# A change to a kernel

A Trainium2 kernel in Tile for eight cores. Each change is traced through the code before it is run; then its result is given, and at the end why.

## The inputs

From the reference program:

~~~python
kernel_name = 'mk_conv_preact_d2_conv_nchw512_33f758'
~~~

The reference program's inputs, by name, type and shape, before any split over the cores:

~~~text
x: bfloat16 [16, 512, 64, 64]
L0_conv_W: bfloat16 [512, 537]
L0_conv_bias: bfloat16 [512]
L1_conv_w1: bfloat16 [32, 512]
L1_conv_b1: bfloat16 [32]
L1_conv_w2: bfloat16 [512, 32]
L1_conv_b2: bfloat16 [512]
~~~

## The kernel

This version passes the check below.

~~~python
import numpy as np
import ml_dtypes
from concourse import mybir
from concourse.libnrt import get_dma_mask_from_physical, logical_to_physical_core_id
from concourse.libnrt import PhysicalAddress
from contextlib import ExitStack
import concourse.bass as bass
BF = mybir.dt.bfloat16
F32 = mybir.dt.float32
ET = mybir.EngineType
OP = mybir.AluOpType
AF = mybir.ActivationFunctionType
NEG = -3.0e38
Q = 1024
def input_shard_spec():
    return {"x": (("core_a", "core_b", "hbm"), None, None, None)}
def selectors():
    sel = np.zeros((128, 32 * 25 + 103), np.float32)
    for pr in range(2):
        for pc in range(16):
            for di in range(5):
                for dj in range(5):
                    sel[(pr + di) * 20 + pc + dj, (pr * 16 + pc) * 25 + di * 5 + dj] = 1.0
    return sel
def kernel(tc, ins, outs):
    nc = tc.nc
    x, out = ins["x"], outs[0]
    W, bias = ins["L0_conv_W"], ins["L0_conv_bias"]
    w1, b1, w2, b2 = ins["L1_conv_w1"], ins["L1_conv_b1"], ins["L1_conv_w2"], ins["L1_conv_b2"]
    xv = x.rearrange("b (c p) h w -> b c p (h w)", p=128)
    ov = out.rearrange("b (c p) h w -> b c p (h w)", p=128)
    oall = out.rearrange("(s b) (c p) h w -> b c p s (h w)", b=2, p=128)
    sel_h = nc.inline_tensor(selectors().astype(ml_dtypes.bfloat16))
    id_np = np.eye(128, dtype=np.float32)
    id_h = nc.inline_tensor(id_np.astype(ml_dtypes.bfloat16))
    grp_np = np.kron(np.eye(8, dtype=np.float32), np.full((16, 16), 1.0 / 16, np.float32))
    gd_h = nc.inline_tensor(np.concatenate([grp_np, id_np - grp_np], 1) / 4096.0)
    io_h = nc.inline_tensor(np.broadcast_to(np.arange(7, dtype=np.float32), (128, 4, 7)).copy())
    ones_np = np.zeros((128, 224), np.float32)
    ones_np[:25, 96:128] = 1.0
    ones_h = nc.inline_tensor(ones_np.astype(ml_dtypes.bfloat16))
    with ExitStack() as es:
        cst = es.enter_context(tc.sbuf_pool(name="cst", bufs=1))
        big = es.enter_context(tc.sbuf_pool(name="big", bufs=1))
        xp = es.enter_context(tc.sbuf_pool(name="xp", bufs=8))
        wk = es.enter_context(tc.sbuf_pool(name="wk", bufs=2))
        sm = es.enter_context(tc.sbuf_pool(name="sm", bufs=2))
        dr = es.enter_context(tc.tile_pool(name="dr", bufs=8, space=bass.MemoryType.DRAM))
        psA = es.enter_context(tc.psum_pool(name="psA", bufs=4))
        psB = es.enter_context(tc.psum_pool(name="psB", bufs=4))
        fes = ExitStack()
        fx = fes.enter_context(tc.sbuf_pool(name="fx", bufs=1))
        fw = fes.enter_context(tc.sbuf_pool(name="fw", bufs=2))
        def ps(shape=(128, 512), dt=F32):
            return psA.tile(list(shape), dt, name="ps", tag="ps")
        def psb(shape=(128, 512)):
            return psB.tile(list(shape), F32, name="cb", tag="cb")
        xt = {}
        def load_x(b, cs=range(4)):
            for c in cs:
                t = xp.tile([128, 4096], BF, name="xt", tag="xt")
                eng = nc.sync if c % 2 == 0 or b else nc.scalar
                eng.dma_start(out=t[:], in_=xv[b, c])
                xt[b, c] = t
        nc.scalar.preload_act_table_set("natural_log_exp_and_others")
        ident = cst.tile([128, 128], BF, name="ident")
        nc.scalar.dma_start(out=ident[:], in_=id_h[:])
        load_x(0)
        gd = cst.tile([128, 256], F32, name="gd")
        nc.sync.dma_start(out=gd[:], in_=gd_h[:])
        eps6 = cst.tile([128, 1], F32, name="eps6")
        nc.vector.memset(eps6[:], 1e-6)
        eps5 = cst.tile([128, 1], F32, name="eps5")
        nc.vector.memset(eps5[:], 1e-5)
        gt = fx.tile([128, 21760 + 16], BF, name="gt")
        nc.gpsimd.memset(gt[:, 21760:21776], 0.0)
        gf = gt[:, 0:21760]
        g = gf.rearrange("p (c C r w) -> p c C r w", c=4, C=4, r=68)
        nc.gpsimd.memset(g[:, :, :, 0:2, :], 0.0)
        nc.gpsimd.memset(g[:, :, :, 66:68, :], 0.0)
        nc.gpsimd.memset(g[:, :, 0, 2:66, 0:2], 0.0)
        nc.gpsimd.memset(g[:, :, 3, 2:66, 18:20], 0.0)
        P = []
        for k in range(1, 7):
            p_t = big.tile([128, 64, 66], BF, name=f"P{k}")
            nc.gpsimd.memset(p_t[:, :, 0:1], NEG)
            nc.gpsimd.memset(p_t[:, :, 65:66], NEG)
            P.append(p_t)
        HA = big.tile([128, 66, 64], BF, name="HA")
        nc.gpsimd.memset(HA[:, 0:1, :], NEG)
        nc.gpsimd.memset(HA[:, 65:66, :], NEG)
        HB = big.tile([128, 65, 64], BF, name="HB")
        nc.gpsimd.memset(HB[:, 0:1, :], NEG)
        nc.gpsimd.memset(HB[:, 64:65, :], NEG)
        gsn = fx.tile([128, 64, 64], BF, name="gsn")
        nc.gpsimd.memset(gsn[:], 0.0)
        sel = fx.tile([128, 903], BF, name="sel")
        ones = cst.tile([128, 224], BF, name="ones")
        kio = cst.tile([128, 4, 7], F32, name="kio")
        small = cst.tile([128, 8], BF, name="small")
        bb = cst.tile([128, 8], F32, name="bb")
        b1f = cst.tile([32, 1], F32, name="b1f")
        WT = fx.tile([128, 4, 512], BF, name="WT")
        W25 = fx.tile([128, 512], BF, name="W25")
        w1T = cst.tile([128, 4, 32], F32, name="w1T")
        w2T = cst.tile([32, 512], F32, name="w2T")
        def setup():
            nc.sync.dma_start(out=sel[:], in_=sel_h[:])
            wraw = HB[:].rearrange("p a b -> p (a b)")[:, 64:64 + 2148].rearrange("p (o c) -> p o c", o=4)
            nc.sync.dma_start(out=wraw, in_=W.rearrange("(o p) c -> p o c", p=128))
            nc.sync.dma_start(out=ones[:], in_=ones_h[:])
            HAf = HA[:].rearrange("p a b -> p (a b)")
            w1r = HAf[0:32, 64:576]
            nc.sync.dma_start(out=w1r, in_=w1[:, :])
            w2r = HAf[:, 1024:1152].rearrange("p (c e) -> p c e", c=4)
            nc.sync.dma_start(out=w2r, in_=w2.rearrange("(c p) e -> p c e", p=128))
            nc.sync.dma_start(out=kio[:], in_=io_h[:])
            nc.gpsimd.dma_start(out=small[:, 0:4], in_=bias.rearrange("(c p) -> p c", p=128))
            nc.gpsimd.dma_start(out=small[:, 4:8], in_=b2.rearrange("(c p) -> p c", p=128))
            b1r = cst.tile([32, 1], BF, name="b1r")
            nc.gpsimd.dma_start(out=b1r[:], in_=b1.rearrange("(e o) -> e o", o=1))
            nc.gpsimd.tensor_copy(out=bb[:], in_=small[:])
            nc.gpsimd.tensor_copy(out=b1f[:], in_=b1r[:])
            nc.gpsimd.memset(W25[:], 0.0)
            for k in range(4):
                pt = ps((128, 512), BF)
                for o in range(4):
                    nc.tensor.transpose(pt[:, o * 128:(o + 1) * 128], wraw[:, o, k * 128:(k + 1) * 128], ident[:])
                nc.vector.tensor_copy(out=WT[:, k, :], in_=pt[:])
            pt = ps((128, 512), BF)
            for o in range(4):
                nc.tensor.transpose(pt[0:25, o * 128:(o + 1) * 128], wraw[:, o, 512:537], ident[:])
            nc.vector.tensor_copy(out=W25[0:25, :], in_=pt[0:25, :])
            pt = ps((128, 512), BF)
            for k in range(4):
                nc.tensor.transpose(pt[:, k * 32:(k + 1) * 32], w1r[:, k * 128:(k + 1) * 128], ident[0:32, 0:32])
            nc.vector.tensor_copy(out=w1T[:], in_=pt[:, 0:128].rearrange("p (k e) -> p k e", k=4))
            pt = ps((128, 512), BF)
            for k in range(4):
                nc.tensor.transpose(pt[0:32, k * 128:(k + 1) * 128], w2r[:, k, :], ident[:])
            nc.vector.tensor_copy(out=w2T[:], in_=pt[0:32, :])
        def group_stats(sy, sx, want_d, tag):
            pg = ps((128, 12))
            if sx is not None:
                nc.tensor.matmul(pg[:, 0:4], lhsT=gd[:, 0:128], rhs=sx, start=True, stop=False, skip_group_check=True)
                nc.tensor.matmul(pg[:, 8:12], lhsT=gd[:, 128:256], rhs=sx, start=True, stop=False, skip_group_check=True)
                nc.tensor.matmul(pg[:, 0:4], lhsT=gd[:, 0:128], rhs=sy[:, 0:4], start=False, stop=True, skip_group_check=True)
                nc.tensor.matmul(pg[:, 4:8], lhsT=gd[:, 0:128], rhs=sy[:, 4:8], start=True, stop=True, skip_group_check=True)
                nc.tensor.matmul(pg[:, 8:12], lhsT=gd[:, 128:256], rhs=sy[:, 0:4], start=False, stop=True, skip_group_check=True)
            else:
                nc.tensor.matmul(pg[:, 0:8], lhsT=gd[:, 0:128], rhs=sy, start=True, stop=True)
            msq = sm.tile([128, 4], F32, name="msq" + tag)
            nc.scalar.activation(out=msq[:], in_=pg[:, 0:4], func=AF.Square)
            e2e = sm.tile([128, 4], F32, name="e2e" + tag)
            nc.scalar.activation(out=e2e[:], in_=pg[:, 4:8], func=AF.Identity, bias=eps5[:])
            r = sm.tile([128, 4], F32, name="r" + tag)
            for c in range(4):
                nc.scalar.activation(out=r[:, c:c + 1], in_=msq[:, c:c + 1], func=AF.Ln, scale=-1.0, bias=e2e[:, c:c + 1])
            nc.scalar.activation(out=r[:], in_=r[:], func=AF.Exp, scale=-0.5)
            return pg, r
        SX, gst = {}, {}
        def stats(b):
            SX[b] = sm.tile([128, 8], F32, name="SX")
            sx = SX[b]
            def pe_sum(src, dst):
                p1 = ps()
                for i in range(8):
                    nc.tensor.matmul(p1[:], lhsT=ident[:], rhs=src(i), start=(i == 0), stop=(i == 7))
                nc.scalar.activation(out=p1[:], in_=p1[:], func=AF.Copy, accum_out=dst)
            for c in range(4):
                xc = xt[b, c]
                if b == 1 or c < 2:
                    st = sm.tile([128, 8, 6], F32, name="st")
                    me = sm.tile([128, 2], F32, name="me")
                    for i in range(8):
                        nc.vector.bn_stats(out=st[:, i, :], in_=xc[:, i * 512:(i + 1) * 512])
                    nc.vector.bn_aggr(out=me[:], in_=st[:].rearrange("p a b -> p (a b)"))
                    nc.vector.tensor_scalar(out=sx[:, c:c + 1], in0=me[:, 0:1], scalar1=4096.0, scalar2=None, op0=OP.mult)
                    sq1 = sm.tile([128, 1], F32, name="sq1")
                    nc.vector.scalar_tensor_tensor(out=sq1[:], in0=me[:, 0:1], scalar=me[:, 0:1], in1=me[:, 1:2], op0=OP.mult, op1=OP.add)
                    nc.vector.tensor_scalar(out=sx[:, 4 + c:5 + c], in0=sq1[:], scalar1=4096.0, scalar2=None, op0=OP.mult)
                    continue
                pe_sum(lambda i: xc[:, i * 512:(i + 1) * 512], sx[:, c:c + 1])
                if c == 3:
                    for hh in range(2):
                        x2 = xc[:, hh * 2048:(hh + 1) * 2048].rearrange("p (h w) -> p h w", h=32)
                        nc.vector.tensor_tensor(out=P[4][:, hh * 32:hh * 32 + 32, 1:65], in0=x2, in1=x2, op=OP.mult)
                    pe_sum(lambda i: P[4][:, 8 * i:8 * i + 8, 1:65], sx[:, 4 + c:5 + c])
                else:
                    nc.scalar.activation(out=P[3][:, :, 1:65], in_=xc[:].rearrange("p (h w) -> p h w", h=64), func=AF.Square, accum_out=sx[:, 4 + c:5 + c])
            pg, r = group_stats(sx[:], None, False, "a")
            m = sm.tile([128, 4], F32, name="m")
            nb = sm.tile([128, 4], F32, name="nb")
            nc.vector.tensor_copy(out=m[:], in_=pg[:, 0:4])
            nc.vector.scalar_tensor_tensor(out=nb[:], in0=m[:], scalar=-1.0, in1=r[:], op0=OP.mult, op1=OP.mult)
            gst[b] = (m, r, nb)
        def front(b, mid=lambda: None):
            m, r, nb = gst[b]
            for C in range(4):
                lo, hi = max(0, 16 * C - 2), min(64, 16 * C + 18)
                o0 = lo - (16 * C - 2)
                for c in range(4):
                    x3 = xt[b, c][:].rearrange("p (h w) -> p h w", h=64)
                    if c == 3 or (b == 1 and c == 2):
                        nc.scalar.activation(out=g[:, c, C, 2:66, o0:o0 + hi - lo], in_=x3[:, :, lo:hi], func=AF.Identity,
                                             bias=nb[:, c:c + 1], scale=r[:, c:c + 1])
                        continue
                    nc.vector.tensor_scalar(out=g[:, c, C, 2:66, o0:o0 + hi - lo], in0=x3[:, :, lo:hi],
                                            scalar1=m[:, c:c + 1], scalar2=r[:, c:c + 1], op0=OP.subtract, op1=OP.mult)
            gview = gsn[:].rearrange("p (R pr) (C pc) -> p pr pc C R", pr=2, pc=16)
            for h in range(2):
                if b == 0:
                    T = P[1 + h][:, 0:32, 1:65].rearrange("p r (t q) -> p r t q", t=2)
                else:
                    T = fw.tile([128, 32, 2, 32], BF, name="T", bufs=1)[:]
                for j in range(4):
                    pt = psb() if b == 0 else ps()
                    for i in range(16):
                        n = j * 16 + i
                        C, R = 2 * h + n // 32, n % 32
                        for c in range(4):
                            o0 = ((c * 4 + C) * 68 + 2 * R) * 20
                            nc.tensor.matmul(pt[:, i * 32:(i + 1) * 32], lhsT=gt[:, o0:o0 + 128],
                                             rhs=g[:, c, C, 2 * R + 2:2 * R + 4, 2:18], start=(c == 0), stop=(c == 3))
                    cp = nc.vector.tensor_copy if b == 0 else nc.scalar.copy
                    cp(out=T[:, j * 8:(j + 1) * 8], in_=pt[:].rearrange("p (a t q) -> p a t q", a=8, t=2))
                for jj in range(2):
                    pn = psb() if b == 0 else ps()
                    phs = []
                    for i2 in range(2):
                        j = jj * 2 + i2
                        ph = psA.tile([128, 8, 64], F32, name="ph", tag="ps")
                        phs.append(ph)
                        for i in range(8):
                            o0 = (j * 8 + i) * 25
                            nc.tensor.matmul(ph[:, i, :], lhsT=sel[:, o0:o0 + 128], rhs=T[:, :, :, j * 8 + i], start=True, stop=True)
                        sq = fw.tile([128, 512], BF, name="sq")
                        nc.scalar.activation(out=sq[:], in_=ph[:].rearrange("p a b -> p (a b)"), func=AF.Square)
                        nc.tensor.matmul(pn[:], lhsT=ones[:, 96 - 32 * i2:224 - 32 * i2], rhs=sq[:], start=(i2 == 0), stop=(i2 == 1))
                    nrm = fw.tile([128, 512], F32, name="nrm", bufs=1)
                    nc.scalar.activation(out=pn[:], in_=pn[:], func=AF.Ln, bias=eps6[:])
                    nc.scalar.activation(out=nrm[:], in_=pn[:], func=AF.Exp, scale=-0.5)
                    for i2 in range(2):
                        j = jj * 2 + i2
                        nc.vector.tensor_tensor(out=gview[0:32, j // 2, 8 * (j % 2):8 * (j % 2) + 8, 2 * h:2 * h + 2, :],
                                                in0=phs[i2][0:32].rearrange("p a (C R) -> p a C R", C=2),
                                                in1=nrm[32 * i2:32 * i2 + 32].rearrange("p (a C R) -> p a C R", a=8, C=2), op=OP.mult)
            a1 = sm.tile([128, 4, 8], F32, name="a1")
            a2 = sm.tile([128, 4, 4], F32, name="a2")
            sy = sm.tile([128, 8], F32, name="sy")
            for o in range(4):
                osl = slice(o * 128, (o + 1) * 128)
                y = xt[b, o]
                for t in range(8):
                    v = fw.tile([128, 512], BF, name="v", bufs=3)
                    pm = ps()
                    for k in range(4):
                        nc.tensor.matmul(pm[:], lhsT=WT[:, k, osl], rhs=g[:, k, :, 2 + 8 * t:10 + 8 * t, 2:18].rearrange("p C r c -> p r C c"), start=(k == 0), stop=False)
                    nc.tensor.matmul(pm[:], lhsT=W25[:, osl], rhs=gsn[:, 8 * t:8 * t + 8, :], start=False, stop=True)
                    nc.scalar.activation(out=v[:], in_=pm[:], func=AF.Relu, bias=bb[:, o:o + 1], accum_out=a1[:, o, t:t + 1])
                    ysl = y[:, t * 512:(t + 1) * 512]
                    nc.vector.tensor_tensor(out=ysl, in0=ysl, in1=v[:], op=OP.add)
                    if t % 2:
                        i = t // 2
                        jk = fw.tile([128, 1024], BF, name="T", bufs=1)
                        nc.scalar.activation(out=jk[:], in_=y[:, i * 1024:(i + 1) * 1024], func=AF.Square, accum_out=a2[:, o, i:i + 1])
                jk8 = sm.tile([128, 8], F32, name="jk8")
                nc.scalar.activation(out=jk8[:], in_=a1[:, o, :], func=AF.Copy, accum_out=sy[:, o:o + 1])
                jk8 = sm.tile([128, 8], F32, name="jk8")
                nc.scalar.activation(out=jk8[:, 0:4], in_=a2[:, o, :], func=AF.Copy, accum_out=sy[:, 4 + o:5 + o])
            mid()
            pg, r2 = group_stats(sy[:], SX[b][:, 0:4], True, "b")
            gap = sm.tile([128, 4], F32, name="gap")
            for c in range(4):
                nc.scalar.activation(out=gap[:, c:c + 1], in_=pg[:, 8 + c:9 + c], func=AF.Copy, scale=r2[:, c:c + 1])
            ph1 = ps((32, 1))
            for c in range(4):
                nc.tensor.matmul(ph1[:], lhsT=w1T[:, c, :], rhs=gap[:, c:c + 1], start=(c == 0), stop=(c == 3))
            hm = sm.tile([32, 1], F32, name="hm")
            nc.scalar.activation(out=hm[:], in_=ph1[:], func=AF.Relu, bias=b1f[:])
            ph2 = ps((128, 4))
            for c in range(4):
                nc.tensor.matmul(ph2[:, c:c + 1], lhsT=w2T[:, c * 128:(c + 1) * 128], rhs=hm[:], start=True, stop=True)
            s = sm.tile([128, 4], F32, name="s")
            nc.vector.tensor_tensor(out=s[:], in0=ph2[:], in1=bb[:, 4:8], op=OP.add)
            nc.vector.tensor_scalar(out=s[:], in0=s[:], scalar1=0.0, scalar2=None, op0=OP.max)
            qf = sm.tile([128, 4], F32, name="qf")
            ge = sm.tile([128, 4, 5], F32, name="ge")
            nc.vector.tensor_tensor(out=ge[:], in0=s[:].rearrange("p (c o) -> p c o", o=1).broadcast_to([128, 4, 5]), in1=kio[:, :, 1:6], op=OP.is_ge)
            nc.vector.tensor_reduce(out=qf[:], in_=ge[:], op=OP.add, axis=mybir.AxisListType.X)
            q1 = sm.tile([128, 4], F32, name="q1")
            nc.vector.tensor_scalar(out=q1[:], in0=qf[:], scalar1=1.0, scalar2=None, op0=OP.add)
            fb = sm.tile([128, 4], F32, name="fb")
            fs = sm.tile([128, 4], F32, name="fs")
            nc.vector.tensor_tensor(out=fb[:], in0=s[:], in1=qf[:], op=OP.subtract)
            nc.vector.tensor_tensor(out=fb[:], in0=fb[:], in1=r2[:], op=OP.mult)
            nc.vector.tensor_tensor(out=fs[:], in0=q1[:], in1=s[:], op=OP.subtract)
            nc.vector.tensor_tensor(out=fs[:], in0=fs[:], in1=r2[:], op=OP.mult)
            e1 = sm.tile([128, 4, 7], F32, name="e1")
            e2 = sm.tile([128, 4, 7], F32, name="e2")
            def bc(a):
                return a[:].rearrange("p (c o) -> p c o", o=1).broadcast_to([128, 4, 7])
            nc.vector.tensor_tensor(out=e1[:], in0=kio[:], in1=bc(qf), op=OP.is_equal)
            nc.vector.tensor_tensor(out=e1[:], in0=e1[:], in1=bc(fs), op=OP.mult)
            nc.vector.tensor_tensor(out=e2[:], in0=kio[:], in1=bc(q1), op=OP.is_equal)
            nc.vector.tensor_tensor(out=e2[:], in0=e2[:], in1=bc(fb), op=OP.mult)
            nc.vector.tensor_tensor(out=e1[:], in0=e1[:], in1=e2[:], op=OP.add)
            nc.vector.tensor_scalar(out=fb[:], in0=r2[:], scalar1=1.0, scalar2=None, op0=OP.add)
            nc.vector.tensor_tensor(out=e1[:, :, 0], in0=e1[:, :, 0], in1=fb[:], op=OP.add)
            cc_ = sm.tile([128, 4], F32, name="cc_")
            nc.vector.scalar_tensor_tensor(out=cc_[:], in0=pg[:, 0:4], scalar=-2.0, in1=r2[:], op0=OP.mult, op1=OP.mult)
            return e1, cc_
        def pools(b, c, coef, cc_):
            y = xt[b, c]
            y3 = y[:].rearrange("p (h w) -> p h w", h=64)
            tt = nc.vector.tensor_tensor
            MX = OP.max
            M = HB[:, 1:64, :].rearrange("p a b -> p (a b)").rearrange("p (h w) -> p h w", h=64)
            tt(out=M, in0=y3[:, :, 0:63], in1=y3[:, :, 1:64], op=MX)
            tt(out=HA[:, 1:65, 1:63], in0=M[:, :, 0:62], in1=M[:, :, 1:63], op=MX)
            nc.vector.tensor_copy(out=HA[:, 1:65, 0:64:63], in_=M[:, :, 0:63:62])
            tt(out=HB[:, 1:64, :], in0=HA[:, 1:64, :], in1=HA[:, 2:65, :], op=MX)
            tt(out=P[0][:, :, 1:65], in0=HB[:, 0:64, :], in1=HB[:, 1:65, :], op=MX)
            for k in range(1, 6):
                tt(out=HA[:, 1:65, :], in0=P[k - 1][:, :, 0:64], in1=P[k - 1][:, :, 2:66], op=MX)
                tt(out=P[k][:, :, 1:65], in0=HA[:, 0:64, :], in1=HA[:, 2:66, :], op=MX)
            with tc.high_priority():
                dg = wk.tile([128, 7, 128], BF, name="dg", bufs=1)
                for k in range(7):
                    nc.scalar.activation(out=dg[:, k, :], in_=ident[:], func=AF.Copy, scale=coef[:, c, k:k + 1])
                for half in range(2):
                    pm = [psb() for _ in range(4)]
                    order = [0, 1, 2, 3, 4, 5, 6] if half == 0 else [6, 0, 1, 2, 3, 4, 5]
                    for k in order:
                        for i in range(4):
                            t = half * 4 + i
                            rhs = y[:, t * 512:(t + 1) * 512] if k == 0 else P[k - 1][:, 8 * t:8 * t + 8, 1:65]
                            nc.tensor.matmul(pm[i][:], lhsT=dg[:, k, :], rhs=rhs, start=(k == order[0]), stop=(k == order[-1]))
                    for i in range(4):
                        t = half * 4 + i
                        nc.scalar.activation(out=y[:, t * 512:(t + 1) * 512], in_=pm[i][:], func=AF.Identity, bias=cc_[:, c:c + 1])
        def send(b, c, lp, Q):
            y = xt[b, c]
            for q in range(4096 // Q):
                sl = slice(q * Q, (q + 1) * Q)
                if lp is dr:
                    lt = dr.tile([7, 128, Q], BF, name="dland")
                    slot = lambda i: lt[i]
                    src = lt[:, :, :].rearrange("s p q -> p s q")
                else:
                    lt = lp.tile([128, 7, Q], BF, name="land")
                    slot = lambda i: lt[:, i]
                    src = lt[:]
                with tc.collective(replica_groups=[list(range(8))], shared_outs=[lt[:]], sems=1, alternate_barrier_sems=True) as cc:
                    (recv,) = cc.sems
                    for arm in tc.SwitchCoreId([ET.Pool, ET.SP], n=128):
                        r = arm.logical % 8
                        root = arm.logical - r
                        rp = PhysicalAddress.from_phys(logical_to_physical_core_id(root))
                        if r == 0:
                            n = 0
                            for s in range(1, 8):
                                sp = logical_to_physical_core_id(root + s)
                                n += bin(get_dma_mask_from_physical(sp, arm.pa.phys)).count("1")
                            cc.wait_entry_barrier(synchronizes=[lt[:]])
                            cc.wait_inc(recv, n, acquire=[lt[:]])
                            nc.sync.dma_start(out=ov[b, c, :, sl], in_=y[:, sl])
                            nc.sync.dma_start(out=oall[b, c, :, 1:, sl], in_=src)
                        else:
                            cc.remote_dma(
                                slot(r - 1), y[:, sl], remote_sem=recv, pid=rp.pnc, routing_id=rp.rid,
                                dma_engine_mask=get_dma_mask_from_physical(arm.pa.phys, rp.phys),
                            )
        stats(0)
        setup()
        load_x(1)
        coef0 = front(0, lambda: stats(1))
        pools(0, 0, *coef0)
        coef1 = front(1)
        send(0, 0, dr, 2048)
        for c in range(1, 4):
            pools(0, c, *coef0)
            send(0, c, dr, 2048)
        fes.close()
        lp = es.enter_context(tc.sbuf_pool(name="lp", bufs=4))
        for c in range(4):
            pools(1, c, *coef1)
            send(1, c, lp, 1024)
~~~

## The check

Each version is built for the chip and then run in the instruction-level simulator with its race detector on. The run must end, and the outputs must be finite and agree with the reference within bounds. A version can fail by a data race, a semaphore race, a deadlock, NaN or inf, wrong values, a read of memory that it has not written, or a refusal by the build. The simulator fills memory that was never written with NaN and refuses most reads of bytes that still belong to an earlier tile. Tile gives a tile its slot at its first write; tiles of one tag take their slots in the order in which the code first writes them, while other ready work may be reordered; a deadlock over slots is found when the kernel is built.

## Change 1, to the kernel above

~~~diff
--- before.py
+++ after.py
@@ -68,6 +68,8 @@
         load_x(0)
         gd = cst.tile([128, 256], F32, name="gd")
         nc.sync.dma_start(out=gd[:], in_=gd_h[:])
+        negid = cst.tile([128, 128], BF, name="negid")
+        nc.scalar.mul(out=negid[:], in_=ident[:], mul=-1.0)
         eps6 = cst.tile([128, 1], F32, name="eps6")
         nc.vector.memset(eps6[:], 1e-6)
         eps5 = cst.tile([128, 1], F32, name="eps5")
@@ -82,10 +84,19 @@
         nc.gpsimd.memset(g[:, :, 3, 2:66, 18:20], 0.0)
         P = []
         for k in range(1, 7):
-            p_t = big.tile([128, 64, 66], BF, name=f"P{k}")
-            nc.gpsimd.memset(p_t[:, :, 0:1], NEG)
-            nc.gpsimd.memset(p_t[:, :, 65:66], NEG)
-            P.append(p_t)
+            wd = 68 if k == 4 else 66
+            fl = big.tile([128, 64 * 68 if k in (4, 6) else 64 * 66], BF, name=f"P{k}")
+            full = fl[:, 0:64 * wd].rearrange("p (h w) -> p h w", w=wd)
+            ed = (wd - 64) // 2
+            if k < 6:
+                nc.gpsimd.memset(full[:, :, 0:ed], NEG)
+                nc.gpsimd.memset(full[:, :, 64 + ed:wd], NEG)
+            P.append((full, ed, fl))
+        def pin(k, r0, r1, dc=0):
+            full, ed, _ = P[k - 1]
+            return full[:, r0:r1, ed + dc:ed + dc + 64]
+        A5 = P[4][2][:, 0:66 * 64].rearrange("p (h w) -> p h w", w=64)
+        A6 = P[5][2][:, 0:68 * 64].rearrange("p (h w) -> p h w", w=64)
         HA = big.tile([128, 66, 64], BF, name="HA")
         nc.gpsimd.memset(HA[:, 0:1, :], NEG)
         nc.gpsimd.memset(HA[:, 65:66, :], NEG)
@@ -169,7 +180,7 @@
                 nc.scalar.activation(out=p1[:], in_=p1[:], func=AF.Copy, accum_out=dst)
             for c in range(4):
                 xc = xt[b, c]
-                if b == 1 or c < 2:
+                if c < 2:
                     st = sm.tile([128, 8, 6], F32, name="st")
                     me = sm.tile([128, 2], F32, name="me")
                     for i in range(8):
@@ -181,13 +192,18 @@
                     nc.vector.tensor_scalar(out=sx[:, 4 + c:5 + c], in0=sq1[:], scalar1=4096.0, scalar2=None, op0=OP.mult)
                     continue
                 pe_sum(lambda i: xc[:, i * 512:(i + 1) * 512], sx[:, c:c + 1])
-                if c == 3:
+                if b == 0 and c == 3:
                     for hh in range(2):
                         x2 = xc[:, hh * 2048:(hh + 1) * 2048].rearrange("p (h w) -> p h w", h=32)
-                        nc.vector.tensor_tensor(out=P[4][:, hh * 32:hh * 32 + 32, 1:65], in0=x2, in1=x2, op=OP.mult)
-                    pe_sum(lambda i: P[4][:, 8 * i:8 * i + 8, 1:65], sx[:, 4 + c:5 + c])
+                        nc.vector.tensor_tensor(out=pin(5, hh * 32, hh * 32 + 32), in0=x2, in1=x2, op=OP.mult)
+                    pe_sum(lambda i: pin(5, 8 * i, 8 * i + 8), sx[:, 4 + c:5 + c])
                 else:
-                    nc.scalar.activation(out=P[3][:, :, 1:65], in_=xc[:].rearrange("p (h w) -> p h w", h=64), func=AF.Square, accum_out=sx[:, 4 + c:5 + c])
+                    sq4 = sm.tile([128, 4], F32, name="sq4")
+                    for i in range(4):
+                        nc.scalar.activation(out=pin(4 - b, 16 * i, 16 * i + 16), in_=xc[:, i * 1024:(i + 1) * 1024].rearrange("p (h w) -> p h w", h=16),
+                                             func=AF.Square, accum_out=sq4[:, i:i + 1])
+                    jk8 = sm.tile([128, 8], F32, name="jk8")
+                    nc.scalar.activation(out=jk8[:, 0:4], in_=sq4[:], func=AF.Copy, accum_out=sx[:, 4 + c:5 + c])
             pg, r = group_stats(sx[:], None, False, "a")
             m = sm.tile([128, 4], F32, name="m")
             nb = sm.tile([128, 4], F32, name="nb")
@@ -201,7 +217,7 @@
                 o0 = lo - (16 * C - 2)
                 for c in range(4):
                     x3 = xt[b, c][:].rearrange("p (h w) -> p h w", h=64)
-                    if c == 3 or (b == 1 and c == 2):
+                    if c == 3 or (b == 1 and c >= 1):
                         nc.scalar.activation(out=g[:, c, C, 2:66, o0:o0 + hi - lo], in_=x3[:, :, lo:hi], func=AF.Identity,
                                              bias=nb[:, c:c + 1], scale=r[:, c:c + 1])
                         continue
@@ -210,7 +226,7 @@
             gview = gsn[:].rearrange("p (R pr) (C pc) -> p pr pc C R", pr=2, pc=16)
             for h in range(2):
                 if b == 0:
-                    T = P[1 + h][:, 0:32, 1:65].rearrange("p r (t q) -> p r t q", t=2)
+                    T = pin(2 + 4 * h, 0, 32).rearrange("p r (t q) -> p r t q", t=2)
                 else:
                     T = fw.tile([128, 32, 2, 32], BF, name="T", bufs=1)[:]
                 for j in range(4):
@@ -310,38 +326,74 @@
             cc_ = sm.tile([128, 4], F32, name="cc_")
             nc.vector.scalar_tensor_tensor(out=cc_[:], in0=pg[:, 0:4], scalar=-2.0, in1=r2[:], op0=OP.mult, op1=OP.mult)
             return e1, cc_
-        def pools(b, c, coef, cc_):
+        def pools(b, c, coef, cc_, cuts=(0, 64), leaves=False, after=None):
             y = xt[b, c]
             y3 = y[:].rearrange("p (h w) -> p h w", h=64)
             tt = nc.vector.tensor_tensor
             MX = OP.max
             M = HB[:, 1:64, :].rearrange("p a b -> p (a b)").rearrange("p (h w) -> p h w", h=64)
-            tt(out=M, in0=y3[:, :, 0:63], in1=y3[:, :, 1:64], op=MX)
-            tt(out=HA[:, 1:65, 1:63], in0=M[:, :, 0:62], in1=M[:, :, 1:63], op=MX)
-            nc.vector.tensor_copy(out=HA[:, 1:65, 0:64:63], in_=M[:, :, 0:63:62])
-            tt(out=HB[:, 1:64, :], in0=HA[:, 1:64, :], in1=HA[:, 2:65, :], op=MX)
-            tt(out=P[0][:, :, 1:65], in0=HB[:, 0:64, :], in1=HB[:, 1:65, :], op=MX)
-            for k in range(1, 6):
-                tt(out=HA[:, 1:65, :], in0=P[k - 1][:, :, 0:64], in1=P[k - 1][:, :, 2:66], op=MX)
-                tt(out=P[k][:, :, 1:65], in0=HA[:, 0:64, :], in1=HA[:, 2:66, :], op=MX)
+            def hmax(out, k, r0, r1, sh):
+                tt(out=out, in0=pin(k, r0, r1, -sh), in1=pin(k, r0, r1, sh), op=MX)
+            dg = wk.tile([128, 7, 128], BF, name="dg", bufs=1)
             with tc.high_priority():
-                dg = wk.tile([128, 7, 128], BF, name="dg", bufs=1)
                 for k in range(7):
                     nc.scalar.activation(out=dg[:, k, :], in_=ident[:], func=AF.Copy, scale=coef[:, c, k:k + 1])
-                for half in range(2):
-                    pm = [psb() for _ in range(4)]
-                    order = [0, 1, 2, 3, 4, 5, 6] if half == 0 else [6, 0, 1, 2, 3, 4, 5]
-                    for k in order:
-                        for i in range(4):
-                            t = half * 4 + i
-                            rhs = y[:, t * 512:(t + 1) * 512] if k == 0 else P[k - 1][:, 8 * t:8 * t + 8, 1:65]
-                            nc.tensor.matmul(pm[i][:], lhsT=dg[:, k, :], rhs=rhs, start=(k == order[0]), stop=(k == order[-1]))
-                    for i in range(4):
-                        t = half * 4 + i
-                        nc.scalar.activation(out=y[:, t * 512:(t + 1) * 512], in_=pm[i][:], func=AF.Identity, bias=cc_[:, c:c + 1])
-        def send(b, c, lp, Q):
+            for B0, B1 in zip(cuts[:-1], cuts[1:]):
+                def ext(off):
+                    return (B0 + off if B0 else 0), min(64, B1 + off)
+                e0, e1 = ext(5)
+                h0, h1 = max(0, e0 - 1), min(64, e1 + 1)
+                tt(out=M[:, h0:h1], in0=y3[:, h0:h1, 0:63], in1=y3[:, h0:h1, 1:64], op=MX)
+                tt(out=HA[:, 1 + h0:1 + h1, 1:63], in0=M[:, h0:h1, 0:62], in1=M[:, h0:h1, 1:63], op=MX)
+                nc.vector.tensor_copy(out=HA[:, 1 + h0:1 + h1, 0:64:63], in_=M[:, h0:h1, 0:63:62])
+                n0, n1 = max(0, e0 - 1), min(63, e1)
+                tt(out=HB[:, 1 + n0:1 + n1, :], in0=HA[:, 1 + n0:1 + n1, :], in1=HA[:, 2 + n0:2 + n1, :], op=MX)
+                tt(out=pin(1, e0, e1), in0=HB[:, e0:e1, :], in1=HB[:, e0 + 1:e1 + 1, :], op=MX)
+                for k in range(2, 5 if leaves else 7):
+                    e0, e1 = ext(6 - k)
+                    r0, r1 = max(0, e0 - 1), min(64, e1 + 1)
+                    hmax(HA[:, 1 + r0:1 + r1, :], k - 1, r0, r1, 1)
+                    tt(out=pin(k, e0, e1), in0=HA[:, e0:e1, :], in1=HA[:, e0 + 2:e1 + 2, :], op=MX)
+                if leaves:
+                    e0, e1 = ext(2)
+                    hmax(A5[:, 1 + e0:1 + e1, :], 4, e0, e1, 1)
+                    hmax(A6[:, 2 + e0:2 + e1, :], 4, e0, e1, 2)
+                    if B0 == 0:
+                        nc.vector.tensor_copy(out=A5[:, 0:1, :], in_=A5[:, 2:3, :])
+                        nc.vector.tensor_copy(out=A6[:, 0:2, :], in_=A6[:, 4:6, :])
+                    if B1 == 64:
+                        nc.vector.tensor_copy(out=A5[:, 65:66, :], in_=A5[:, 63:64, :])
+                        nc.vector.tensor_copy(out=A6[:, 66:68, :], in_=A6[:, 62:64, :])
+                with tc.high_priority():
+                    ts = list(range(B0 // 8, B1 // 8))
+                    for bi, batch in enumerate([ts[i:i + 4] for i in range(0, len(ts), 4)]):
+                        pm = {t: psb() for t in batch}
+                        ks = list(range(5 if leaves else 7))
+                        if bi and not leaves:
+                            ks = [6] + ks[:6]
+                        for i, k in enumerate(ks):
+                            for t in batch:
+                                rhs = y[:, t * 512:(t + 1) * 512] if k == 0 else pin(k, 8 * t, 8 * t + 8)
+                                nc.tensor.matmul(pm[t][:], lhsT=dg[:, k, :], rhs=rhs, start=(i == 0), stop=(not leaves and i == len(ks) - 1))
+                        if leaves:
+                            for k, A in ((5, A5), (6, A6)):
+                                sh = 2 * (k - 4)
+                                for t in batch:
+                                    lo, hi = A[:, 8 * t:8 * t + 8, :], A[:, 8 * t + sh:8 * t + sh + 8, :]
+                                    pd = ps()
+                                    nc.tensor.matmul(pd[:], lhsT=ident[:], rhs=lo, start=True, stop=False)
+                                    nc.tensor.matmul(pd[:], lhsT=negid[:], rhs=hi, start=False, stop=True)
+                                    d = dp.tile([128, 512], BF, name="d")
+                                    nc.scalar.activation(out=d[:], in_=pd[:], func=AF.Relu)
+                                    nc.tensor.matmul(pm[t][:], lhsT=dg[:, k, :], rhs=hi, start=False, stop=False)
+                                    nc.tensor.matmul(pm[t][:], lhsT=dg[:, k, :], rhs=d[:], start=False, stop=(k == 6))
+                        for t in batch:
+                            nc.scalar.activation(out=y[:, t * 512:(t + 1) * 512], in_=pm[t][:], func=AF.Identity, bias=cc_[:, c:c + 1])
+                if after:
+                    after(B0, B1)
+        def send(b, c, lp, Q, r0=0, r1=64):
             y = xt[b, c]
-            for q in range(4096 // Q):
+            for q in range(r0 * 64 // Q, r1 * 64 // Q):
                 sl = slice(q * Q, (q + 1) * Q)
                 if lp is dr:
                     lt = dr.tile([7, 128, Q], BF, name="dland")
@@ -383,6 +435,7 @@
             send(0, c, dr, 2048)
         fes.close()
         lp = es.enter_context(tc.sbuf_pool(name="lp", bufs=4))
+        dp = es.enter_context(tc.sbuf_pool(name="dp", bufs=4))
         for c in range(4):
-            pools(1, c, *coef1)
-            send(1, c, lp, 1024)
+            pools(1, c, *coef1, cuts=(0, 16, 32, 48, 64) if c == 3 else (0, 64), leaves=True,
+                  after=lambda B0, B1: send(1, c, lp, 1024, B0, B1))
~~~

### Trace

1. Hunks in order.
 - `negid`, [128,128] BF in `cst`, written by `nc.scalar.mul` from `ident`.
 - `P` becomes flat tiles. P4 has width 68 and edge 2. P6 has 4352 elements, width 66 and no edge memsets. Views `A5` and `A6` lie over P5 and P6.
 - `stats`: for b=1, c=2 and c=3 go to PE sums and chunked Square into P3, with a new tag `sq4`.
 - `front`: for b=1, c=1 moves to ScalarE. T for h=1 moves from P3 to P6.
 - `pools`: row cuts, leaves through A5/A6, and PSUM `pd` from tag `ps`.
 - `send` takes a row range. A pool `dp` is opened after `fes.close()`.

2. Shapes. P5 holds 64*66 = 4224 = 66*64 elements, so A5 fits exactly. P6 holds 64*68 = 4352 = 68*64, so A6 fits exactly. For P4, `pin(4, .., dc=-2)` is columns 0:64 and dc=+2 is 4:68. Edges 0:2 and 66:68 are memset to NEG. Nothing leaves a tile.

3. Is P6 read where nothing wrote it? In b=0, `hmax` reads at most P5, since k runs to 6 and the source is k-1. In the pools of b=0, P6 is read only as `pin(6, ...)`, columns 1:65, which the last `tt` writes. T in P6 rows 0:32 is filled by four copies of 8 rows before the `sel` matmuls read it. The missing edge memsets are harmless.

4. Do the squares of stats(1) spoil T or pools? They go to `pin(4 - b)`, which is P3 for b=1, interior columns only. T now lies in P2 and P6. `pools(0,0)` rewrites P3's interior before reading it, and Tile tracks overlaps. Each `sq4[:, i:i+1]` is written by its chunk before the Copy that sums all four. For b=1, `nb` and `r` exist for c=1. Closed.

5. Leaf algebra. A5[1+r] is the horizontal max of P4 at ±1, and P5[r] = max(A5[r], A5[r+2]). `sh = 2*(k-4)` gives 2 for k=5. A6[2+r] uses ±2, and the pair is A6[r], A6[r+4], with sh = 4. P4 has radius 4, so the two shifts give radii 5 and 6 without holes.
 Top: A5[0] = A5[2], and A6[0:2] = A6[4:6], so row 0 pairs H[2] with itself and row 1 pairs H[3] with itself. Bottom: A5[65] = A5[63], and A6[66:68] = A6[62:64], giving H[60] and H[61]. This is clipped pooling, and NEG never enters a subtraction because each column max has one real operand.

6. max = hi + relu(lo - hi). `pd` opens with start=True on `ident`/lo and closes on `negid`/hi. `d` rounds the difference to bf16, a small relative error. `pm[t]` starts at k=0 and stops on the k=6 `d` matmul, with both products weighted by `dg[:, k]`. Each tile fills one 2 KiB bank, and psA and psB have four each, so no `first_mm` clears another group's bits; the Trainium skill's PSUM page says the clear covers exactly the bank.

7. Cuts (0,16,32,48,64), first trip: e = 0..21, h = 0..22. HB[1:22] comes from HA[1:22] and HA[2:23], and P1[0:21] reads HB[0:22]. For k=2, e = 0..20 and P1 rows 0..20 are read. For k=4, e = 0..18. A5[1:19] and A6[2:20] are written; t=1 needs A5 up to 17 and A6 up to 19. Covered.
 Middle trip 16..32: e = 21..37, h = 20..38. Does `M`, aliased on HB, destroy needed rows? It covers HB flat 1324..2458, and then HB[21:38] is rebuilt from HA[21:39]. P1[21:37] reads HB[21:38]. Closed. k=2 has r = 19..37, with P1 rows present.
 Last trip: e = 53..64, h = 52..64. M ends at flat 4096, so the NEG row HB[64] survives. n = 52..63 and HB[54:65] is read. HA[65] remains NEG.

8. In-place y: trip 1 overwrites rows 0..15, while trip 2 reads rows from 20 on for the pools and 16..31 for k=0. The later trips read from B0+4. No row is read after being rewritten.

9. `after` calls `send(1, c, lp, 1024, B0, B1)` in the same iteration, so `c` is right. Ranges are 0:1, 1:2, 2:3 and 3:4 for c=3, and 0:4 otherwise. That is still 16 collectives in one order. The sent rows are disjoint from rows rewritten later. `after` stands outside the high-priority block.

10. Slots. `dg` has one buffer, written first by the activations, and the next one waits for this channel's matmuls, as before. `pm` takes two or four psB slots, released by the Identity activations. `pd` and `d` have four each, and none of their releases depends on a later `pd`. No cycle appears.

11. SBUF in bytes, each tile padded to 32.
 - cst 4864, with negid's 256.
 - big: 4*8448 + 2*8704 + 8448 + 8320 = 67968.
 - xp 65536; dg 1792.
 - sm: 1440 per buffer, twice, 2880.
 - fx: 43552 + 8192 + 1824 + 4096 + 1024 = 58688.
 - fw: T 4096, sq 2048, nrm 2048, v 3072 = 11264.

 The total is 212992, which is exactly 208 KiB. The Trainium skill's SBUF page gives 224 KiB less 16 KiB of scratch, about 208 KiB. So the sum fits with no spare byte if the pools get all of it. Any further reserve by the builder would overflow, and no printed line shows one. After `fes.close()`, lp 57344 + dp 4096 = 61440 is under the 69952 released.

12. Operands. `negid` and `d` are bf16 in SBUF, as are the rhs rows. Relu reads PSUM and writes SBUF. `nc.scalar.mul` with a constant is a ScalarE operation, and `ident` is loaded before it.

13. Weighing. No order, shape or value fault was found. The riskiest new access is the cut pooling over HB and A6, closed by `n0, n1 = max(0, e0 - 1), min(63, e1)` and the two A6 edge copies. The remaining danger is the build's space limit, which the sum reaches exactly without passing. The forecast is a pass, with refusal for space as the alternative.

Verdict before the run: it passes the check (chance of passing: 70 in 100).

### Result

The version was refused by the build.

~~~text
ValueError: Not enough space for pool "fw" with 11 kb per partition, max_allocated=0 in MemoryType.SB. There was 10.84375 kb per partition left
Pool allocated at kernel.py:62
~~~

## Trying a fix

Pool "fw" asks for 11 kb, or 11264 bytes, and finds 10.84375 kb, or 11104: 160 bytes short. Step 11's sum puts 201728 bytes before fw, so 212832 are usable here, not the 212992 it allowed. The change adds 256 bytes for `negid`, 256 each for P4 and P6, and 64 for `sq4`: 832, where the original had 672 spare. A repair must free at least 160 bytes while fx and fw are open. `negid` is read only in the leaves branch, after `fes.close()`, yet `cst.tile` holds it from the start. P4 and P6 need their width and `sq4` frees too little, so `negid` moves into `dp` with one buffer.

~~~diff
--- before.py
+++ after.py
@@ -69,6 +69,4 @@
         gd = cst.tile([128, 256], F32, name="gd")
         nc.sync.dma_start(out=gd[:], in_=gd_h[:])
-        negid = cst.tile([128, 128], BF, name="negid")
-        nc.scalar.mul(out=negid[:], in_=ident[:], mul=-1.0)
         eps6 = cst.tile([128, 1], F32, name="eps6")
         nc.vector.memset(eps6[:], 1e-6)
@@ -437,4 +435,6 @@
         lp = es.enter_context(tc.sbuf_pool(name="lp", bufs=4))
         dp = es.enter_context(tc.sbuf_pool(name="dp", bufs=4))
+        negid = dp.tile([128, 128], BF, name="negid", bufs=1)
+        nc.scalar.mul(out=negid[:], in_=ident[:], mul=-1.0)
         for c in range(4):
             pools(1, c, *coef1, cuts=(0, 16, 32, 48, 64) if c == 3 else (0, 64), leaves=True,
~~~

The move leaves 11360 bytes for fw's 11264, so 96 stay spare. Later lp and dp take 57344 + 4096 + 256 = 61696 of the 69952 released. `negid` is written before any leaves call reads it, and Tile orders that write after the last use of the released bytes. The cut pooling, the padded leaves and the PSUM groups recount cleanly; a hidden race or slot fault in the new send order is the remaining risk. Chance of passing: 86 in 100.

The patched version passed the check.

The run confirms that moving `negid` into `dp` lets every pool fit and that the later pools still build; the patched version was not run on a chip. It cures the fault for the check and keeps the whole change. Building `negid` early is given up: its write now waits for the last use of the released pools `fx` and `fw`. Single buffers for small `sm` tiles such as `st` would be another place to mend.

## Why change 1 failed

Pools that are open together must fit the space per partition. The build enforces this, as the message shows; the Trainium skill's SBUF page gives only a rounded figure of usable space. The exact budget is inferred from the message, and no printed line says what takes the remainder. Before the change the lines were protected only by spare bytes, fewer than the change adds.

On a chip. The build refuses this version, so no program exists and nothing reaches a chip.

The trace in hindsight. Step 11 went wrong. Its sum is right: recounted, every pool agrees and the total is 212992. The error is in the comparison: "which is exactly 208 KiB" sets the sum against a figure that the SBUF page gives only as approximate, after one named reserve. "No printed line shows one" was then taken as evidence that no further reserve exists, and step 13 forecast a pass on a margin of zero.

The printed code already showed the danger. The passing kernel sums to 212160, 832 below 208 KiB, and the change spends exactly those bytes, so any reserve of the builder beyond the named 16 KiB meant refusal. The trace named the right place and the right alternative, then ranked it below the pass.

Step 6 is loose: the clear covers the bank on the quadrants written, here all four, so its conclusion stands for the `pd` and `pm` groups it traces. Steps 5, 7, 8 and 9 hold on recount, and the patched version, which leaves their lines as they were, passed.

To carry over. When a change adds tiles to pools that already nearly fill SBUF, add up all pools open together in padded bytes, and do not read the skill's rounded 208 KiB as exact: a sum with no spare byte should be forecast as a refusal.
